# A change to a kernel

A Trainium2 kernel in raw Bass. Each change is traced through the code before it is run; then its result is given, and at the end why.

## The inputs

The reference program's inputs, by name, type and shape:

~~~text
x: float32 [16, 128, 256]
ctx_2048: float32 [16, 128, 512]
g_xattn: float32 [1]
g_ffn: float32 [1]
L0_xattn_Wq: float32 [256, 1024]
L0_xattn_Wkv: float32 [512, 2048]
L0_xattn_null_kv: float32 [2, 64]
L0_xattn_Wout: float32 [1024, 256]
L0_xattn_ln_scale: float32 [256]
L0_xattn_ln_bias: float32 [256]
L0_ffn_w_gate: float32 [768, 256]
L0_ffn_w_up: float32 [768, 256]
L0_ffn_w_down: float32 [256, 768]
~~~

## The kernel

This version passes the check below. Parts that the changes do not touch are left out, as marked.

~~~python
from contextlib import ExitStack
import concourse.bass as bass
from concourse import mybir
ALU = mybir.AluOpType
ACT = mybir.ActivationFunctionType
AX = mybir.AxisListType
F32 = mybir.dt.float32
F32R = mybir.dt.float32r
I16 = mybir.dt.int16
U16 = mybir.dt.uint16
I32 = mybir.dt.int32
P = 128
EPS_LN = 1e-5
EPS_OUT = 1e-6
QMAX = 32767.0
WMAX = 7.0
WBLOCK = 32
MIN_SCALE = 1e-12
RSQRT_MAGIC = 1597463007.0
NEWTON = 3
TERMS = ((0, 0), (0, 1), (1, 0))
def wait(engine, sem, value):
    if not isinstance(value, int) or value > 0:
        engine.wait_ge(sem, value)
class Chain:
    def __init__(self, engine, sem, per):
        self.engine, self.sem, self.per = engine, sem, per
    def start(self, call, done=0):
        self.base, self.k = call * self.per, done
    def count(self, ins):
        self.k += 1
        ins.then_inc(self.sem, 1)
    def wait(self):
        self.engine.wait_ge(self.sem, self.base + self.k)
    def link(self, ins):
        self.count(ins)
        self.wait()
    def end(self):
        assert self.k == self.per, (self.k, self.per)
def gated_cross_attention_ffn(nc, x, ctx, g_xattn, g_ffn, Wq, Wkv, null_kv, Wout, ln_scale, ln_bias,
                              w_gate, w_up, w_down, out):
    B, S, D = x.shape
    C = ctx.shape[2]
    INNER = Wq.shape[1]
    DH = null_kv.shape[1]
    HEADS = INNER // DH
    I = w_gate.shape[0]
    GB = 2
    NG = B // GB
    TG = GB * S
    KD, KC, KF = D // P, C // P, INNER // P
    NS = KF
    KI = I // P
    NT = B * S // P
    QW = S + 2
    NK = S + 1
    NBK = I * D // P // WBLOCK
    SCALE = float(DH) ** -0.5
    PRO = (["X", "Ca", "q0", "Cb", "q2", "q4", "q6", "k0", "k2", "k4", "k6"] +
           ["V00", "V10", "V01", "V11", "X", "Ca", "Cb", "W"])
    PRO_BEFORE = {2: 1, 3: 1, 4: 2, 5: 1, 6: 2, 7: 1, 8: 1, 9: 1}
    PLAN = ([["Q0"], ["Q1"], ["Q2"], ["Q3"], ["Q4"], ["Q5", "V00"], ["Q6", "V10"], ["Q7", "X"]],
            ["V01", "null", "Ca", "V11", "Cb", "W"])
    PLAN_PENULT = ([["Q0"], ["Q1"], ["Q2"], ["Q3"], ["Q4"], ["V00"], ["Q5"], ["Q6"]], ["null", "V10", "W"])
    PLAN_FINAL = ([["V01"], ["V11"], ["Q7", "F0"], ["F1"], ["F2"], ["F3"], ["F4"], ["F5", "F6"]],
                  ["null", "F7", "F8", "W"])
    BODY, PENULT, FINAL = ([u for step in steps + [tail] for u in step if u != "null"]
                           for steps, tail in (PLAN, PLAN_PENULT, PLAN_FINAL))
    LOOPED = NG - 2
    def units(g):
        if isinstance(g, str):
            return PRO, 0
        if isinstance(g, int) and g == NG - 1:
            return FINAL, len(PRO) + LOOPED * len(BODY) + len(PENULT)
        return (PENULT if isinstance(g, int) and g == LOOPED else BODY), g * len(BODY) + len(PRO)
    def plan(g):
        if isinstance(g, int) and g >= LOOPED:
            return (PLAN_PENULT, PLAN_FINAL)[g - LOOPED]
        return PLAN
    def is_split(kind):
        return kind[0] in "XCF"
    def copied(g, pos):
        first = units(g)[1]
        if isinstance(g, str):
            return pos + 1
        if isinstance(g, int) and g == NG - 1:
            return first - (NG - 1) + pos + 1
        return g * (len(BODY) - 1) + len(PRO) + pos + 1
    def low_made(g, pos):
        if isinstance(g, str):
            return sum(map(is_split, PRO[:pos + 1]))
        before = LOOPED if isinstance(g, int) and g > LOOPED else g
        return before * sum(map(is_split, BODY)) + sum(map(is_split, PRO)) + sum(map(is_split, units(g)[0][:pos + 1]))
    def parity(g, pos):
        if isinstance(g, str) or isinstance(g, int):
            return (units(g)[1] + pos) % 2
        return (len(PRO) + pos) % 2
    def feeds(g):
        return not isinstance(g, int) or g < LOOPED
# ... lines 100 to 102 left out
    x2_dram = nc.dram_tensor("x2_scratch", (B, S, D), F32, kind="Internal").ap()
    x2_t = x2_dram.rearrange("b s d -> s b d")
    keep, att, ffn = ExitStack(), ExitStack(), ExitStack()
    with keep:
        stack = [keep]
        def sb(name, shape, dt=F32):
            return stack[0].enter_context(nc.sbuf_tensor(name, shape, dt))
        def sem(name):
            return keep.enter_context(nc.semaphore(name))
        ident = sb("ident", [P, P])
        ones = sb("ones", [1, P])
        gates = sb("gates", [P, 2])
        mean_var = sb("mean_var", [P, NT, 2])
        x2_max = sb("x2_max", [P, NT])
        x2_min = sb("x2_min", [P, NT])
        pause = sb("pause", [P, 1])
        spare = sb("spare", [P, 1])
        small = sb("small", [P, 64])
        stack[0] = att
        wv = [sb(f"wv{i}", [P, KC, INNER], F32R) for i in range(2)]
        craw = sb("craw", [P, GB, C])
        wk = [sb(f"wk{i}", [P, KC, INNER], F32R) for i in range(2)]
        wq = [sb(f"wq{i}", [P, KD, INNER], F32R) for i in range(2)]
        wout = [sb(f"wout{i}", [P, KF, D], F32R) for i in range(2)]
        fraw = sb("fraw", [P, 3, NBK, WBLOCK])
        fint = sb("fint", [P, NBK, WBLOCK], I16)
        fs = sb("fs", [P, 2, NBK])
# ... lines 130 to 150 left out
        pT = sb("pT", [P, 2, 4, P])
# ... lines 152 to 154 left out
        NST = 7
        STW = 1024
        stage = sb("stage", [P, NST, STW])
        nkw = sb("nkw", [P, NS * GB, 2])
        nvm = sb("nvm", [P, KF, HEADS])
        nvr = [sb(f"nvr{i}", [P, KF, HEADS], F32R) for i in range(2)]
        ncol = sb("ncol", [P, 2])
        late.close()
        att.close()
        CH = 1024
        stack[0] = ffn
        early = ExitStack()
        stack[0] = early
        wg = [sb(f"wg{i}", [P, KD, I], F32R) for i in range(2)]
        wu = [sb(f"wu{i}", [P, KD, I], F32R) for i in range(2)]
        early.close()
        stack[0] = ffn
        oI = [sb("oI0", [P, 2, KI, 512], F32R)]
        wd = [sb(f"wd{i}", [P, KI, D], F32R) for i in range(2)]
        early = ExitStack()
# ... lines 175 to 186 left out
        xlast = sb("xlast", [P, 2, 2, D])
        early.close()
        early = ExitStack()
        stack[0] = early
        prod = sb("prod", [P, 2, CH])
        early.close()
        stack[0] = ffn
        xT = [sb(f"xT{i}", [P, KD, B * S], F32R) for i in range(2)]
        gate = sb("gate", [P, KI, B * S])
        NCH = KI * B * S // CH
        HC = CH // 2
        GS = 6
        tgi = sb("tgi", [P, GS, HC], I16)
        tsi = sb("tsi", [P, GS, HC], U16)
        tui = sb("tui", [P, 4, CH], I16)
        early = ExitStack()
        stack[0] = early
        tsg = sb("tsg", [P, 4, HC])
        early.close()
        stack[0] = ffn
        tpi = sb("tpi", [P, 4, CH], I16)
# ... lines 208 to 217 left out
        amax = sb("amax", [P, 4, 2 * 4 * KI])
        ffn.close()
        bank = [keep.enter_context(nc.psum_tensor(f"bank{i}", [P, 512], F32)) for i in range(8)]
        score_bank = [[bank[0], bank[1]], [bank[2], bank[3]]]
        pt_bank, pv_bank = bank[4], bank[5]
        unit_bank = [bank[6], bank[7]]
        stage_in = [sem(f"stage_in{i}") for i in range(NST)]
        wsplit_hi, wsplit_lo = sem("wsplit_hi"), sem("wsplit_lo")
        const_in, const_ready, null_ready = sem("const_in"), sem("const_ready"), sem("null_ready")
        ident_ready, ident_zero = sem("ident_ready"), sem("ident_zero")
        tanh_done = sem("tanh_done")
        x_in, ctx_in, xres_in, x2_out = sem("x_in"), sem("ctx_in"), sem("xres_in"), sem("x2_out")
        xn_ready = sem("xn_ready")
        unit_done, unit_hi, unit_lo, w_free = sem("unit_done"), sem("unit_hi"), sem("unit_lo"), sem("w_free")
        scores_done, max_done, exp_done = sem("scores_done"), sem("max_done"), sem("exp_done")
        rinv_done, norm_done, pnull_done = sem("rinv_done"), sem("norm_done"), sem("pnull_done")
        pt_done, pt_copied, null_hi = sem("pt_done"), sem("pt_copied"), sem("null_hi")
        pv_done, ot_hi, ot_lo = sem("pv_done"), sem("ot_hi"), sem("ot_lo")
        ln1_chain, ln2_chain, ln3_chain, prep_chain = (sem("ln1_chain"), sem("ln2_chain"), sem("ln3_chain"),
                                                       sem("prep_chain"))
        xgb_ready, x2_ready, x2_stats = sem("xgb_ready"), sem("x2_ready"), sem("x2_stats")
        fint_ready, fw_ready = sem("fint_ready"), sem("fw_ready")
        fraw_in = [sem(f"fraw_in{i}") for i in range(3)]
        x2all_in = sem("x2all_in")
        fchain, gm_t, gm_1, gm_b = sem("fchain"), sem("gm_t"), sem("gm_1"), sem("gm_b")
        scale_ready = sem("scale_ready")
        xi_ready, xf_ready, xt_done, xt_hi, xt_lo = (sem("xi_ready"), sem("xf_ready"), sem("xt_done"),
                                                     sem("xt_hi"), sem("xt_lo"))
        gu_done, gu_out, gu_max = sem("gu_done"), sem("gu_out"), sem("gu_max")
        gi_ready, sg_ready, si_ready, p_ready = sem("gi_ready"), sem("sg_ready"), sem("si_ready"), sem("p_ready")
        pi_scalar, pi_pool = sem("pi_scalar"), sem("pi_pool")
        xaffine, xi_first = sem("xaffine"), sem("xi_first")
        ui_ready, o_ready, oi_ready, oh_ready, ol_ready = (sem("ui_ready"), sem("o_ready"), sem("oi_ready"),
                                                           sem("oh_ready"), sem("ol_ready"))
        ti_ready, tu_ready, fin_scaled = sem("ti_ready"), sem("tu_ready"), sem("fin_scaled")
        down_done, y_ready, y_last = sem("down_done"), sem("y_ready"), sem("y_last")
        xres_ld = [sem(f"xres_ld{i}") for i in range(2)]
        y_out = [sem(f"y_out{i}") for i in range(2)]
        y_out_last, xlast_in = sem("y_out_last"), sem("xlast_in")
        block = keep.enter_context(nc.Block())
        wq_r = Wq.rearrange("(k p) f -> p k f", p=P)
        wkv_r = Wkv.rearrange("(k p) f -> p k f", p=P)
        wout_r = Wout.rearrange("(k p) f -> p k f", p=P)
        pieces = [([w[:, k, :] for w in wq], wq_r[:, k, :], SCALE, None) for k in range(KD)]
        pieces += [([w[:, k, :] for w in wk], wkv_r[:, k, 0:INNER], 1.0, None) for k in range(KC)]
        pieces += [([w[:, k, :] for w in wv], wkv_r[:, k, INNER:], 1.0, None) for k in range(KC)]
        pieces += [([w[:, 4 * j:4 * j + 4, :] for w in wout], wout_r[:, 4 * j:4 * j + 4, :], 1.0, 4) for j in range(2)]
        NPC = len(pieces)
        READY_Q, READY_K, READY_V = KD, KD + KC, KD + 2 * KC
        def stage_view(i, fold):
            s = stage[:, i % NST, :]
            return s if fold is None else s.rearrange("p (a b) -> p a b", a=fold)
        fw_r = [w_gate.rearrange("(j p) h -> p j h", p=P), w_up.rearrange("(j p) h -> p j h", p=P), w_down.rearrange("(j p) i -> p j i", p=P)]
        def unit_view(kind, hl):
            if kind[0] == "Q":
                return qk[:, int(kind[1]), :, 0:S]
            if kind[0] in "qk":
                c, a = int(kind[1]), GB * "qk".index(kind[0])
                return qk[:, c:c + 2, a:a + GB, 0:S]
            if kind[0] == "V":
                b, h = int(kind[1]), int(kind[2])
                return v[:, b, 4 * h:4 * h + 4, :].rearrange("p c d -> p (c d)")
            if kind == "X":
                return xnT[hl][:, :, :]
            if kind[0] == "C":
                b = "ab".index(kind[1])
                return ctxT[hl][:, :, b * S:(b + 1) * S]
            i = int(kind[1])
            m, r = i // 3, i % 3
            if m < 2:
                return (wg, wu)[m][hl][:, :, 2 * r * P:(2 * r + 2) * P]
            return wd[hl][:, 2 * r:2 * r + 2, :]
        def unit_psum(kind, bk):
            if kind[0] == "Q":
                return bk[:, :].rearrange("p (a s) -> p a s", s=S)
            if kind[0] in "qk":
                return bk[:, :].rearrange("p (c a s) -> p c a s", c=2, s=S)
            if kind[0] == "V":
                return bk[:, :]
            if kind[0] == "C":
                return bk[:, :].rearrange("p (a s) -> p a s", s=S)
            return bk[:, :].rearrange("p (a s) -> p a s", s=2 * P)
        def gate_piece(n):
            return gate[:, n % KI, n // KI * HC:(n // KI + 1) * HC]
        def by_vector(q):
            return q % 4 == 3
        def pool_made(q):
            return sum(not by_vector(i) for i in range(q + 1))
        def magnitude_by_scalar(q):
            return q % 3 != 0
        def up_piece(n):
            return up[:, n % KI, n // KI * HC:(n // KI + 1) * HC]
        def ui(n):
            return tui[:, n % 4 // 2, n % 2 * HC:(n % 2 + 1) * HC]
        def oint(n):
            return tui[:, 2 + n % 4 // 2, n % 2 * HC:(n % 2 + 1) * HC]
        @block.sync
        def _(sp):
            sp.dma_start(xa[:, :, :], x_t[:, 0:GB, :]).then_inc(x_in, 16)
            for i, (_, src, _, fold) in enumerate(pieces):
                if i >= NST:
                    sp.wait_ge(wsplit_lo, i - NST + 1)
                sp.dma_start(stage_view(i, fold), src).then_inc(stage_in[i % NST], 16)
                if i == READY_Q - 1:
                    sp.dma_start(craw[:, :, :], ctx_t[:, 0:GB, :]).then_inc(ctx_in, 16)
# ... lines 323 to 328 left out
            for m in range(3):
                sp.dma_start(fraw[:, m, :, :].rearrange("p n w -> p (n w)").rearrange(
                    "p (j h) -> p j h", j=(KI, KI, 2)[m]), fw_r[m]).then_inc(fraw_in[m], 16)
            def group_dma(g):
                if feeds(g):
                    sp.wait_ge(unit_done, g * len(BODY) + len(PRO) - 3)
                    sp.dma_start(xa[:, :, :], x_t[:, bass.ds((g + 2) * GB, GB), :]).then_inc(x_in, 16)
                    sp.wait_ge(unit_done, g * len(BODY) + len(PRO) - 1)
                    sp.dma_start(craw[:, :, :], ctx_t[:, bass.ds((g + 2) * GB, GB), :]).then_inc(ctx_in, 16)
                if not (isinstance(g, int) and g == 0):
                    sp.wait_ge(x2_ready, g)
                    sp.dma_start(x2_t[:, bass.ds((g - 1) * GB, GB), :], y[:, :, :]).then_inc(x2_out, 16)
                sp.dma_start(xr[:, :, :], x_t[:, bass.ds(g * GB, GB), :]).then_inc(xres_in, 16)
            group_dma(0)
# ... lines 343 to 347 left out
            sp.wait_ge(x2_out, 16 * (NG - 1))
            sp.dma_start(x2all[:, 0:(NG - 1) * GB, :], x2_t[:, 0:(NG - 1) * GB, :]).then_inc(x2all_in, 16)
            sp.wait_ge(x2_ready, NG)
            sp.dma_start(x2_t[:, (NG - 1) * GB:, :], x2all[:, (NG - 1) * GB:, :]).then_inc(x2_out, 16)
            sp.wait_ge(x2_out, 16 * NG)
            sp.wait_ge(xi_ready, NT // 2 - 1)
            def load_residual(t):
                sp.dma_start(xres[:, t % 2, :, :], x2_t[:, 2 * t:2 * t + 2, :]).then_inc(xres_ld[t % 2], 16)
            load_residual(0)
            load_residual(1)
            sp.wait_ge(gu_out, 8 * KI)
            sp.dma_start(xlast[:, :, :, :].rearrange("p t b d -> p (t b) d"), x2_t[:, NT - 4:, :]).then_inc(xlast_in, 16)
            for t in range(NT // 2):
                o = out_t[:, 2 * t:2 * t + 2, :]
                if t < 6:
                    sp.wait_ge(y_ready, t + 1)
                    sp.dma_start(o, yout[:, t % 2, :, :]).then_inc(y_out[t % 2], 16)
                else:
                    sp.wait_ge(y_last, t - 5)
                    sp.dma_start(o, xlast[:, t % 2, :, :]).then_inc(y_out_last, 16)
                if t + 2 < NT // 2 - 2:
                    load_residual(t + 2)
# ... lines 370 to 375 left out
            def unit_read(g, pos):
                if is_split(units(g)[0][pos]):
                    pe.wait_ge(unit_lo, low_made(g, pos))
                else:
                    pe.wait_ge(unit_hi, copied(g, pos))
# ... lines 381 to 474 left out
            def scores(g, c):
                if isinstance(g, int) and g == NG - 1 and f"Q{c}" in FINAL:
                    unit_read(g, FINAL.index(f"Q{c}"))
                wait(pe, exp_done, g * NS + c - 1)
                for b in range(GB):
                    for h in range(2):
                        rows = slice(h * DH, (h + 1) * DH)
                        last = mm(score_bank[c % 2][h][:, b * QW:b * QW + QW], qk[rows, c, b, 0:S],
                                  qk[rows, c, GB + b, 0:QW], start=True, stop=True)
                last.then_inc(scores_done, 1)
            def prob_transposes(g, c):
                pe.wait_ge(norm_done, g * NS + c + 1)
                wait(pe, pt_copied, g * (NS + 1) + c)
                for u in range(4):
                    last = nc.tensor.transpose(pt_bank[:, u * P:(u + 1) * P], probs[:, c % 2, u, 0:S], ident[:, :])
                last.then_inc(pt_done, 1)
            def null_transposes(g):
                wait(pe, pnull_done, g * NS + NS)
                wait(pe, pt_copied, g * (NS + 1) + NS)
                for b in range(GB):
                    last = nc.tensor.transpose(pt_bank[0:HEADS, b * S:(b + 1) * S], pnull[:, b, :], ident[:, :])
                last.then_inc(pt_done, 1)
            def values(g, c):
                wait(pe, pt_copied, g * (NS + 1) + c + 1)
                wait(pe, ot_lo, g * NS + c)
                for b in range(GB):
                    for h in range(2):
                        rows = slice(h * DH, (h + 1) * DH)
                        last = mm(pv_bank[rows, b * S:(b + 1) * S], v[:, b, c, rows],
                                  pT[:, c % 2, 2 * h + b, :], start=True, stop=True)
                last.then_inc(pv_done, 1)
# ... lines 506 to 536 left out
            def global_max(n):
                pe.wait_ge(gm_t, 2 * n + 1)
                nc.tensor.transpose(bank[0][0:1, 0:P], small[:, 0:1], ident[:, :]).then_inc(gm_1, 1)
                pe.wait_ge(gm_t, 2 * n + 2)
                mm(bank[1][:, 0:1], ones[:, :], small[0:1, 1:2], start=True, stop=True).then_inc(gm_b, 1)
            def x_transposes(t):
                pe.wait_ge(xf_ready, t + 1)
                if t >= 2:
                    pe.wait_ge(xt_lo, t - 1)
                for k in range(KD):
                    for b in range(2):
                        last = nc.tensor.transpose(unit_bank[t % 2][:, (2 * k + b) * P:(2 * k + b + 1) * P],
                                                   xf[:, t % 2, b, k * P:(k + 1) * P], ident[:, :])
                last.then_inc(xt_done, 1)
# ... lines 551 to 591 left out
            def high(dst, src, scale=1.0):
                return nc.scalar.activation(dst, src, act_copy, scale=scale)
            def split(g, pos):
                seq, first = units(g)
                kind = seq[pos]
                if kind == "W" and not isinstance(g, str):
                    return
                act.wait_ge(unit_done, first + pos + 1)
                if kind == "W":
                    high(wnull[0][:, :], unit_bank[parity(g, pos)][0:HEADS, 0:D]).then_inc(unit_hi, 1)
                else:
                    high(unit_view(kind, 0), unit_psum(kind, unit_bank[parity(g, pos)])).then_inc(unit_hi, 1)
# ... lines 604 to 617 left out
            def out_high(g, c):
                wait(act, pv_done, g * NS + c + 1)
                high(oT[0][:, c, :], pv_bank[:, 0:TG]).then_inc(ot_hi, 1)
# ... lines 621 to 664 left out
            def x_float(t):
                act.wait_ge(xi_ready if t else xi_first, max(t, 1))
                if t >= 2:
                    act.wait_ge(xt_done, t - 1)
                high(xf[:, t % 2, :, :], xi[:, t % 2, :, :]).then_inc(xf_ready, 1)
            def x_high(t):
                act.wait_ge(xt_done, t + 1)
                high(xT[0][:, :, t * TG:(t + 1) * TG],
                     unit_bank[t % 2][:, :].rearrange("p (k s) -> p k s", k=KD)).then_inc(xt_hi, 1)
            def gu(m, n):
                tg, j = n // KI, n % KI
                q = m * 4 * KI + n
                act.wait_ge(gu_done, q + 1)
                nc.scalar.activation((gate, up)[m][:, j, tg * 512:(tg + 1) * 512], bank[2 + q % 4][:, :],
                                     act_copy).then_inc(gu_out, 1)
# ... lines 680 to 699 left out
            def sigmoid(q):
                n = HC if q < 4 * KI else 1
                act.wait_ge(gi_ready, q + 1)
                if q >= 4 and by_vector(q - 4):
                    act.wait_ge(p_ready, q - 3)
                elif q >= 4:
                    act.wait_ge(si_ready, pool_made(q - 4))
                nc.scalar.activation(tsg[:, q % 4, 0:n], tgi[:, q % GS, 0:n], ACT.Sigmoid,
                                     scale=small[:, 10:11]).then_inc(sg_ready, 1)
# ... lines 709 to 728 left out
            def up_integers(n):
                if n >= 4:
                    act.wait_ge(oi_ready, n - 3)
                nc.scalar.activation(ui(n), up_piece(n), act_copy, scale=small[:, 12:13]).then_inc(tu_ready, 1)
            def finish(t):
                act.wait_ge(down_done, 2 * t + 2)
                if t >= 2:
                    act.wait_ge(y_out[t % 2], 16 * (t // 2))
                for b in range(2):
                    last = high(yout[:, t % 2, b, :], bank[(2 * t + b) % 8][:, 0:D], small[:, 20:21])
                last.then_inc(fin_scaled, 1)
# ... lines 740 to 756 left out
        def _(dve):
            V = nc.vector
            def low(dst, src, hi, f=1.0):
                if f == 1.0:
                    return V.tensor_tensor(dst, src, hi.bitcast(F32), ALU.subtract)
                return V.scalar_tensor_tensor(out=dst, in0=src, scalar=f, in1=hi.bitcast(F32), op0=ALU.mult,
                                              op1=ALU.subtract)
            def rsqrt_start(link, var, r, eps):
                link(V.tensor_scalar(r[1], var, eps, None, ALU.add))
                link(V.tensor_scalar(r[0].bitcast(I32), r[1].bitcast(I32), -0.5, RSQRT_MAGIC, ALU.mult, ALU.add))
                newton(link, r)
            def newton(link, r):
                link(V.scalar_tensor_tensor(out=r[2], in0=r[0], scalar=-0.5, in1=r[0], op0=ALU.mult, op1=ALU.mult))
                link(V.tensor_tensor(r[2], r[2], r[1], ALU.mult))
                link(V.scalar_tensor_tensor(out=r[0], in0=r[2], scalar=1.5, in1=r[0], op0=ALU.add, op1=ALU.mult))
            def rsqrt_end(link, r):
                for _ in range(NEWTON - 1):
                    newton(link, r)
            def settle():
                V.memset(pause[:, :], 0.0)
            NRS = 2 + 3 * NEWTON
# ... lines 778 to 780 left out
            def ln_stats(n):
                dve.wait_ge(x_in, (n + 1) * 16)
                ln1.start(n)
                for b in range(GB):
                    last = V.bn_stats(bn[:, b, :], xa[:, b, :])
                ln1.link(last)
                settle()
                for b in range(GB):
                    last = V.bn_aggr(mv[:, b, :], bn[:, b, :])
                ln1.link(last)
            def ln_rstd():
                r = [rs[:, i, :] for i in range(3)]
                rsqrt_start(ln1.link, mv[:, 0:2, 1], r, EPS_LN)
                rsqrt_end(ln1.link, r)
                ln1.end()
            def ln_apply():
                for b in range(GB):
                    last = V.tensor_scalar(xa[:, b, :], xa[:, b, :], mv[:, b, 0:1], rs[:, 0, b:b + 1],
                                           ALU.subtract, ALU.mult)
                last.then_inc(xn_ready, 1)
            def split(g, pos):
                kind = units(g)[0][pos]
                bk = unit_bank[parity(g, pos)]
                if kind == "W" and isinstance(g, str):
                    dve.wait_ge(unit_hi, copied(g, pos))
                    low(wnull[1][:, :], bk[0:HEADS, 0:D], wnull[0][:, :]).then_inc(w_free, 1)
                elif is_split(kind):
                    dve.wait_ge(unit_hi, copied(g, pos))
                    low(unit_view(kind, 1), unit_psum(kind, bk), unit_view(kind, 0)).then_inc(unit_lo, 1)
# ... lines 810 to 833 left out
            def attention_rstd(g):
                ln2.start(g, 2)
                rsqrt_start(ln2.link, mv[:, 2:4, 1], [rs[:, 4 + i, :] for i in range(3)], EPS_OUT)
            def attention_norm(g, dst):
                rsqrt_end(ln2.link, [rs[:, 4 + i, :] for i in range(3)])
                ln2.end()
                dve.wait_ge(w_free, g + 2)
                dve.wait_ge(xgb_ready, g + 1)
                for b in range(GB):
                    last = V.scalar_tensor_tensor(out=dst[:, b, :], in0=dst[:, b, :], scalar=rs[:, 4, b:b + 1],
                                                  in1=xr[:, b, :], op0=ALU.mult, op1=ALU.add)
                last.then_inc(x2_ready, 1)
            def x2_statistics(g, src):
                dve.wait_ge(x2_ready, g + 1)
                settle()
# ... lines 849 to 857 left out
                V.tensor_copy(mean_var[:, bass.ds(g * GB, GB), :], mv[:, 2:4, :]).then_inc(x2_stats, 1)
            def x2_range(g, src):
                V.tensor_reduce(x2_max[:, bass.ds(g * GB, GB)], src, AX.X, ALU.max)
                V.tensor_reduce(x2_min[:, bass.ds(g * GB, GB)], src, AX.X, ALU.min).then_inc(x2_stats, 1)
            def maxima(g, c):
                dve.wait_ge(scores_done, g * NS + c + 1)
                for h in range(2):
                    last = V.tensor_reduce(nmax[:, c % 2, 2 * h:2 * h + 2],
                                           score_bank[c % 2][h][:, 0:GB * QW].rearrange(
                                               "p (b s) -> p b s", b=GB)[:, :, 0:NK],
                                           AX.X, ALU.max, negate=True)
                last.then_inc(max_done, 1)
            def inverse_sums(g, c):
                wait(dve, exp_done, g * NS + c + 1)
                V.reciprocal(rinv[:, c % 2, :], rowsum[:, c % 2, :]).then_inc(rinv_done, 1)
            def prob_copy(g, c):
                dve.wait_ge(pt_done, g * (NS + 1) + c + 1)
                V.tensor_copy(pT[:, c % 2, :, :], pt_bank[:, :].rearrange("p (u s) -> p u s", u=4)).then_inc(pt_copied, 1)
            def null_low(g):
                dve.wait_ge(null_hi, g + 1)
                low(nullT[1][:, :], pt_bank[0:HEADS, 0:TG], nullT[0][:, :]).then_inc(pt_copied, 1)
            def out_low(g, c):
                dve.wait_ge(ot_hi, g * NS + c + 1)
                low(oT[1][:, c, :], pv_bank[:, 0:TG], oT[0][:, c, :]).then_inc(ot_lo, 1)
            def weight_scales(m):
                dve.wait_ge(fraw_in[m], 16)
                wait(dve, fw_ready, m)
                w = fraw[:, m, :, :]
                V.tensor_reduce(fs[:, 0, :], w, AX.X, ALU.max, apply_absolute_value=True).then_inc(fchain, 1)
                dve.wait_ge(fchain, 3 * m + 1)
                V.tensor_scalar(fs[:, 0, :], fs[:, 0, :], 1.0 / WMAX, MIN_SCALE, ALU.mult, ALU.max).then_inc(fchain, 1)
                dve.wait_ge(fchain, 3 * m + 2)
                V.reciprocal(fs[:, 1, :], fs[:, 0, :]).then_inc(fchain, 1)
                dve.wait_ge(fchain, 3 * m + 3)
            def weight_integers(m):
                bc = fs[:, 1, :].rearrange("p (n o) -> p n o", o=1).to_broadcast([P, NBK, WBLOCK])
                V.tensor_tensor(fint[:, :, :], fraw[:, m, :, :], bc, ALU.mult).then_inc(fint_ready, 1)
            def weight_values(m):
                bc = fs[:, 0, :].rearrange("p (n o) -> p n o", o=1).to_broadcast([P, NBK, WBLOCK])
                dve.wait_ge(fint_ready, m + 1)
                V.tensor_tensor(fraw[:, m, :, :], fint[:, :, :], bc, ALU.mult).then_inc(fw_ready, 1)
            V.memset(ones[:, :], 1.0)
            V.memset(nkw[:, :, :], 0.0).then_inc(prep_chain, 1)
            V.memset(nvm[:, :, :], 0.0).then_inc(prep_chain, 1)
            ln_stats(0)
            ln_rstd()
            ln_apply()
            npos = [0]
            def constants():
                dve.wait_ge(tanh_done, 1)
                dve.wait_ge(prep_chain, 2)
                V.tensor_scalar(gs[:, :], gs[:, :], gates[:, 0:1], None, ALU.mult)
                V.tensor_scalar(gb[:, :], gb[:, :], gates[:, 0:1], None, ALU.mult).then_inc(const_ready, 1)
                V.tensor_scalar(nkw[:, :, 0:1], nkw[:, :, 0:1], ncol[:, 0:1], None, ALU.add)
                diag = nvm[:, :, :].rearrange("p k h -> p (k h)")
                for h in range(2):
                    rows = slice(h * DH, (h + 1) * DH)
                    d = diag[rows, h:h + (HEADS + 2) * (KF - 1) + 1:HEADS + 2]
                    last = V.tensor_scalar(d, d, ncol[rows, 1:2], None, ALU.add)
                last.then_inc(prep_chain, 1)
                dve.wait_ge(prep_chain, 3)
                V.tensor_copy(qk[:, :, GB:2 * GB, S:QW],
                              nkw[:, :, :].rearrange("p (c b) t -> p c b t", b=GB)).then_inc(null_ready, 1)
                V.tensor_copy(nvr[0][:, :, :], nvm[:, :, :]).then_inc(prep_chain, 1)
                dve.wait_ge(prep_chain, 4)
                low(nvr[1][:, :, :], nvm[:, :, :], nvr[0][:, :, :]).then_inc(null_ready, 1)
            for i, (dst, _, f, fold) in enumerate(pieces):
# ... lines 925 to 1012 left out
            def link(ins):
                fc[0] += 1
                ins.then_inc(fchain, 1)
                dve.wait_ge(fchain, fc[0])
            def s1(i):
                return small[:, i:i + 1]
            def global_max(n):
                dve.wait_ge(gm_1, n + 1)
                V.reduce_max(small[0:1, 1:2], bank[0][0:1, 0:P], AX.X).then_inc(gm_t, 1)
                dve.wait_ge(gm_b, n + 1)
            dve.wait_ge(x2_stats, 2 * NG)
            r = [rs3[:, i, :] for i in range(3)]
# ... lines 1025 to 1029 left out
            link(V.tensor_tensor(fa[:, 0, :], fa[:, 0, :], rs3[:, 0, :], ALU.mult))
            V.reduce_max(s1(0), fa[:, 0, :], AX.X).then_inc(gm_t, 1)
            global_max(0)
            link(V.tensor_scalar(s1(4), bank[1][:, 0:1], 1.0 / QMAX, MIN_SCALE, ALU.mult, ALU.max))
            link(V.reciprocal(s1(5), s1(4)))
            link(V.tensor_scalar(fa[:, 2, :], rs3[:, 0, :], s1(5), None, ALU.mult))
            link(V.scalar_tensor_tensor(out=fa[:, 3, :], in0=mean_var[:, :, 0], scalar=-1.0, in1=fa[:, 2, :],
                                        op0=ALU.mult, op1=ALU.mult))
            V.memset(pause[:, :], 0.0).then_inc(xaffine, 1)
            dve.wait_ge(x2all_in, 16)
            for b in range(2):
                last = V.tensor_scalar(xi[:, 0, b, :], x2all[:, b, :], fa[:, 2, b:b + 1], fa[:, 3, b:b + 1],
                                       ALU.mult, ALU.add)
            last.then_inc(xi_first, 1)
            def x_low(t):
                dve.wait_ge(xt_hi, t + 1)
                low(xT[1][:, :, t * TG:(t + 1) * TG], unit_bank[t % 2][:, :].rearrange("p (k s) -> p k s", k=KD),
                    xT[0][:, :, t * TG:(t + 1) * TG]).then_inc(xt_lo, 1)
            def gu_maximum(m, n):
                tg, j = n // KI, n % KI
                q = m * 4 * KI + n
                dve.wait_ge(gu_out, q + 1)
                src = (gate, up)[m][:, j, tg * 512:(tg + 1) * 512]
                if m == 0:
                    V.tensor_reduce(amax[:, 0, n:n + 1], src, AX.X, ALU.max)
                    return V.tensor_reduce(amax[:, 0, 4 * KI + n:4 * KI + n + 1], src, AX.X, ALU.min, negate=True)
                return V.tensor_reduce(amax[:, 1, n:n + 1], src, AX.X, ALU.max, apply_absolute_value=True)
            def scale_column(src):
                V.reduce_max(s1(0), src, AX.X).then_inc(gm_t, 1)
            def scale_row(n):
                dve.wait_ge(gm_1, n + 1)
                V.reduce_max(small[0:1, 1:2], bank[0][0:1, 0:P], AX.X).then_inc(gm_t, 1)
            def scale_values(n, factor_q, s, r, factor):
                dve.wait_ge(gm_b, n + 1)
                link(V.tensor_scalar(s1(s), bank[1][:, 0:1], factor_q, MIN_SCALE, ALU.mult, ALU.max))
                link(V.reciprocal(s1(3), s1(s)))
                V.tensor_scalar(s1(r), s1(3), factor, None, ALU.mult).then_inc(scale_ready, 1)
            def scale(n, src, factor_q, s, r, factor):
                scale_column(src)
                scale_row(n)
                scale_values(n, factor_q, s, r, factor)
# ... lines 1071 to 1078 left out
                    x_low(4 + 2 * (n // KI))
                    x_low(5 + 2 * (n // KI))
            link(last)
            link(V.reduce_max(s1(6), amax[:, 0, 0:4 * KI], AX.X))
            scale(1, amax[:, 0, :], s1(7), 10, 11, s1(4))
            link(V.tensor_scalar(s1(14), s1(10), 1.0 / 65536.0, None, ALU.mult))
            link(V.tensor_scalar(s1(8), s1(14), 1.0 / QMAX, None, ALU.mult))
            gate_c = gate[:, :, :].rearrange("p j t -> p (j t)")
            up_c = up[:, :, :].rearrange("p j t -> p (j t)")
            ahead = 6
            for q in range(ahead):
                gu_maximum(1, q).then_inc(gu_max, 1)
            for q in range(4 * KI):
                if by_vector(q):
                    dve.wait_ge(sg_ready, q + 1)
                    link(V.tensor_scalar(tsi[:, q % GS, :], tsg[:, q % 4, :], 65536.0, None, ALU.mult))
                else:
                    dve.wait_ge(si_ready, pool_made(q))
                V.tensor_tensor_reduce(gate_piece(q), tgi[:, q % GS, :], tsi[:, q % GS, :], -1.0, 0.0,
                                       ALU.mult, ALU.max, amax[:, 2, q:q + 1]).then_inc(p_ready, 1)
                if q + ahead < 4 * KI:
                    gu_maximum(1, q + ahead).then_inc(gu_max, 1)
                if q == 4 * KI - 4:
                    dve.wait_ge(gu_max, 4 * KI)
# ... lines 1103 to 1114 left out
            for q in range(NCH):
                dve.wait_ge(ui_ready, q + 1)
                wait(dve, o_ready, q - 1)
                if magnitude_by_scalar(q):
                    dve.wait_ge(pi_scalar, sum(magnitude_by_scalar(i) for i in range(q + 1)))
                    V.tensor_tensor_reduce(prod[:, q % 2, :], tpi[:, q % 4, :], tui[:, q % 4, :], 1.0, 0.0,
                                           ALU.mult, ALU.max, amax[:, 3, q:q + 1]).then_inc(o_ready, 1)
                else:
                    dve.wait_ge(pi_pool, q // 3 + 1)
                    link(V.tensor_tensor(prod[:, q % 2, :], tpi[:, q % 4, :], tui[:, q % 4, :], ALU.mult))
                    V.tensor_reduce(amax[:, 3, q:q + 1], prod[:, q % 2, :], AX.X, ALU.max,
                                    apply_absolute_value=True).then_inc(o_ready, 1)
            dve.wait_ge(o_ready, NCH)
            scale(4, amax[:, 3, 0:NCH], s1(9), 18, 19, s1(17))
            V.tensor_scalar(s1(20), s1(18), gates[:, 1:2], None, ALU.mult).then_inc(scale_ready, 1)
            dve.wait_ge(scale_ready, 5)
            def o_integers(n):
                dve.wait_ge(ti_ready, n + 1)
                dve.wait_ge(tu_ready, n + 1)
                wait(dve, ol_ready, n - 3)
                V.scalar_tensor_tensor(out=oint(n), in0=tgi[:, n % GS, :], scalar=s1(19), in1=ui(n), op0=ALU.mult,
                                       op1=ALU.mult).then_inc(oi_ready, 1)
            for n in range(2):
                o_integers(n)
            for n in range(4 * KI):
                tg, j = n // KI, n % KI
                if n + 2 < 4 * KI:
                    o_integers(n + 2)
                dve.wait_ge(oh_ready, n + 1)
                low(oI[1][:, tg % 2, j, :], oint(n), oI[0][:, tg % 2, j, :]).then_inc(ol_ready, 1)
            for t in range(6, 8):
                dve.wait_ge(down_done, 2 * t + 2)
                dve.wait_ge(xlast_in, 16)
                for b in range(2):
                    last = V.scalar_tensor_tensor(out=xlast[:, t % 2, b, :], in0=bank[(2 * t + b) % 8][:, 0:D],
                                                  scalar=s1(20), in1=xlast[:, t % 2, b, :], op0=ALU.mult, op1=ALU.add)
                last.then_inc(y_last, 1)
        @block.gpsimd
        def _(pool):
            G = nc.gpsimd
            row = lambda a: a.rearrange("(o n) -> o n", o=1)
            G.memset(ident[:, :], 0.0).then_inc(ident_zero, 1)
            pool.wait_ge(ident_zero, 1)
            G.affine_select(out=ident[:, :], in_=ident[:, :], compare_op=ALU.not_equal, fill=1.0, base=0,
                            pattern=[[-1, P]], channel_multiplier=1).then_inc(ident_ready, 1)
            pool.dma_start(gates[:, 0:1], row(g_xattn).to_broadcast([P, 1])).then_inc(const_in, 16)
            pool.dma_start(gates[:, 1:2], row(g_ffn).to_broadcast([P, 1])).then_inc(const_in, 16)
# ... lines 1162 to 1166 left out
            def normalise(g, c):
                pool.wait_ge(rinv_done, g * NS + c + 1)
                G.tensor_tensor(probs[:, c % 2, :, 0:S], probs[:, c % 2, :, 0:S],
                                rinv[:, c % 2, :].rearrange("p (u o) -> p u o", o=1).to_broadcast([P, 4, S]),
                                ALU.mult).then_inc(norm_done, 1)
                if c == 0 and not (isinstance(g, int) and g == 0):
                    wait(pool, pt_done, g * (NS + 1))
                G.tensor_tensor(pnull[:, :, 2 * c:2 * c + 2].rearrange("p b h -> p h b"),
                                probs[:, c % 2, :, S].rearrange("p (h b) -> p h b", h=2),
                                rinv[:, c % 2, :].rearrange("p (h b) -> p h b", h=2), ALU.mult).then_inc(pnull_done, 1)
            normalise(0, 0)
            pool.wait_ge(const_ready, 1)
            def group(g):
                for c in range(1, NS):
                    if c == 6:
                        pool.wait_ge(xres_in, 16 * (g + 1))
                        G.tensor_tensor(xr[:, :, :], xr[:, :, :],
                                        gb[:, :].rearrange("p (o d) -> p o d", o=1).to_broadcast([P, GB, D]),
                                        ALU.add).then_inc(xgb_ready, 1)
                    normalise(g, c)
                if not (isinstance(g, int) and g == NG - 1):
                    normalise(g + 1, 0)
# ... lines 1189 to 1192 left out
            group(NG - 1)
            pool.wait_ge(xaffine, 1)
            pool.wait_ge(x2all_in, 16)
            for t in range(1, NT // 2):
                if t >= 2:
                    pool.wait_ge(xf_ready, t - 1)
                for b in range(2):
                    n = 2 * t + b
                    last = G.tensor_scalar(xi[:, t % 2, b, :], x2all[:, n, :], fa[:, 2, n:n + 1], fa[:, 3, n:n + 1],
                                           ALU.mult, ALU.add)
                last.then_inc(xi_ready, 1)
            gate_c = gate[:, :, :].rearrange("p j t -> p (j t)")
            up_c = up[:, :, :].rearrange("p j t -> p (j t)")
            pool.wait_ge(scale_ready, 1)
            def gate_integers(q):
                if q >= GS:
                    pool.wait_ge(p_ready, q - GS + 1)
                n, src = (HC, gate_piece(q)) if q < 4 * KI else (1, small[:, 6:7])
                G.tensor_scalar(tgi[:, q % GS, 0:n], src, small[:, 11:12], 1.0, ALU.mult, ALU.mult).then_inc(gi_ready, 1)
            def sigmoid_integers(q):
                n = HC if q < 4 * KI else 1
                pool.wait_ge(sg_ready, q + 1)
                G.tensor_scalar(tsi[:, q % GS, 0:n], tsg[:, q % 4, 0:n], 65536.0, 1.0, ALU.mult,
                                ALU.mult).then_inc(si_ready, 1)
            for q in range(4):
                gate_integers(q)
            for q in range(4 * KI + 1):
                if not by_vector(q):
                    sigmoid_integers(q)
                if q + 4 <= 4 * KI:
                    gate_integers(q + 4)
            pool.wait_ge(scale_ready, 3)
            for q in range(0, NCH, 3):
                if q >= 4:
                    pool.wait_ge(o_ready, q - 3)
                G.tensor_scalar(tpi[:, q % 4, :], gate_c[:, q * CH:(q + 1) * CH], small[:, 16:17], -1.0,
                                ALU.mult, ALU.mult).then_inc(pi_pool, 1)
            def finish(t):
                pool.wait_ge(fin_scaled, t + 1)
                pool.wait_ge(xres_ld[t % 2], 16 * (t // 2 + 1))
                G.tensor_tensor(yout[:, t % 2, :, :], yout[:, t % 2, :, :], xres[:, t % 2, :, :],
                                ALU.add).then_inc(y_ready, 1)
            for n in range(4 * KI):
                tg, j = n // KI, n % KI
                if n >= GS:
                    pool.wait_ge(oi_ready, n - GS + 1)
                G.tensor_scalar(tgi[:, n % GS, :], gate_piece(n), small[:, 16:17], -1.0, ALU.mult,
                                ALU.mult).then_inc(ti_ready, 1)
                if tg >= 2 and j in (3, 5):
                    finish(2 * tg - 5 + j // 2)
            for t in range(4, 6):
                finish(t)
_INS = ['x', 'ctx_2048', 'g_xattn', 'g_ffn', 'L0_xattn_Wq', 'L0_xattn_Wkv', 'L0_xattn_null_kv', 'L0_xattn_Wout',
        'L0_xattn_ln_scale', 'L0_xattn_ln_bias', 'L0_ffn_w_gate', 'L0_ffn_w_up', 'L0_ffn_w_down']
def kernel(**inputs):
# ... lines 1248 to 1253 left out
    for name in _INS:
        a = _np.ascontiguousarray(inputs[name])
        arrays[f"in_{name}"] = a
        args.append(nc.dram_tensor(f"in_{name}", a.shape, _mybir.dt.from_np(a.dtype), kind="ExternalInput").ap())
    shape = arrays["in_x"].shape
    args.append(nc.dram_tensor("out_0", shape, _mybir.dt.float32, kind="ExternalOutput").ap())
# ... lines 1260 to 1262 left out
~~~

## The check

Each version is built for the chip and then run in the instruction-level simulator with its race detector on. The run must end, and the outputs must be finite and agree with the reference within bounds. A version can fail by a data race, a semaphore race, a deadlock, NaN or inf, wrong values, a read of memory that it has not written, or a refusal by the build. The simulator fills memory that was never written with NaN and refuses most reads of bytes that still belong to an earlier tile.

## Change 1, to the kernel above

~~~diff
--- before.py
+++ after.py
@@ -304,7 +304,7 @@
         def pool_made(q):
             return sum(not by_vector(i) for i in range(q + 1))
         def magnitude_by_scalar(q):
-            return q % 3 != 0
+            return q % 4 != 0
         def up_piece(n):
             return up[:, n % KI, n // KI * HC:(n // KI + 1) * HC]
         def ui(n):
~~~

### Trace

1. The diff has one hunk. `magnitude_by_scalar(q)` changes from `q % 3 != 0` to `q % 4 != 0`. In the printed code it is called in the vector loop `for q in range(NCH)`, both for the branch and for the `pi_scalar` count. It touches slots `tpi[:, q % 4, :]`, semaphores `pi_scalar`, `pi_pool` and `o_ready`, and the buffers `prod` and `amax[:, 3, ...]`. The scalar engine's producer of `tpi` is in left-out lines.

2. Sizes. `unit_bank` holds `2*KD*P` = 512 columns, so KD = 2 and D = 256. The unit `wd[hl][:, 2 * r:2 * r + 2, :]` with r up to 2 gives KI = 6. The output loop over `NT // 2` with `t < 6` and `range(6, 8)` gives NT = 16, so B*S = 2048. Then NCH = 6*2048/1024 = 12.

3. Which chunks does GpSimd make? The printed loop is `for q in range(0, NCH, 3)`, so q = 0, 3, 6, 9. This literal 3 is not derived from the changed helper. It writes slots `tpi[:, 0]`, `[:, 3]`, `[:, 2]`, `[:, 1]`, and increments `pi_pool` to 1, 2, 3, 4. Its waits are `scale_ready` 3 once, then `o_ready` 3 for q = 6 and 6 for q = 9. For q = 3 there is no wait inside the loop.

4. Which chunks does the vector engine now take from GpSimd? The `else` branch runs for q = 0, 4, 8, with `dve.wait_ge(pi_pool, q // 3 + 1)`, which gives 1, 2, 3. Before, it ran for 0, 3, 6, 9 with waits 1, 2, 3, 4, matching the producer exactly. The two lists now agree only at q = 0.

5. First trips. At q = 0 the wait `pi_pool` 1 covers slot 0. At q = 1 and 2 the waits are `pi_scalar` 1 and 2. At q = 3, `magnitude_by_scalar(3)` is now true, so the wait is `pi_scalar` >= 3, and `V.tensor_tensor_reduce(prod[:, 1, :], tpi[:, 3, :], tui[:, 3, :], ...)` reads slot 3.

6. Is GpSimd's write of slot 3 for q = 3 ordered with that read? The write is announced only by `pi_pool` reaching 2. At this point the vector engine has seen only `pi_pool` >= 1; its wait for 2 comes at q = 4, after the read has been issued. In the other direction, GpSimd waits for nothing from the vector engine before q = 3. The waits `ui_ready` and `o_ready` q - 1 = 2 concern the up integers and the vector engine's own results. A `pi_scalar` wait could carry the order only if the scalar engine itself waited on GpSimd's q = 3 write. The only printed increments this write makes are on `pi_pool`, and the printed waits on that semaphore are the vector engine's. No printed line closes the pair.

7. The scalar side, in both possible shapes. If it follows the helper, it makes q = 1, 2, 3, 5, 6, 7, 9, 10, 11, and its write of `tpi[:, 3]` for q = 3 also meets GpSimd's write of the same slot, a write against a write. If it instead keeps a literal 3, it makes 8 chunks, while the vector engine's last count at q = 11 is 9, so a hang would follow later. The race of step 6 does not depend on this choice.

8. Middle trip, q = 4. The wait `pi_pool` 2 is met by GpSimd's q = 3. With the helper shape, neither engine makes chunk 4, so `tpi[:, 0]` still holds chunk 0's integers. The product with `tui[:, 0]` for chunk 4 is wrong and could move `amax[:, 3, 4]`. The slot was written at q = 0, so this is not a read of unwritten bytes. Chunk 8 is the same.

9. Does anything hang before then in the helper shape? GpSimd's q = 6 needs `o_ready` 3, met by the vector engine's q = 0 to 2; q = 9 needs 6, met after q = 5, whose own waits ask for nothing beyond `pi_pool` 2. At q = 8 the wait `pi_pool` 3 is met by GpSimd's q = 6. With `scale_ready` 3 unchanged, GpSimd proceeds. The printed waits can all be met.

10. Another place: GpSimd's q = 6 write of slot 2 waits only for `o_ready` 3, and the vector engine's read at q = 6 waits on `pi_scalar` 5 without `pi_pool` 3. The same hole occurs at q = 9, slot 1.

11. Weighing. The unordered access to `tpi[:, 3, :]` exists on every schedule and comes first. Stale products in chunks 4 and 8 come later and may be hidden by the maximum over all chunks. A hang needs the less likely scalar shape and comes only near q = 11. The forecast is a data race, on slot 3 of `tpi`.

Verdict before the run: it fails with a data race (chance of passing: 3 in 100).

### Result

The version failed with a data race.

~~~text
RaceCondition: Single-core race (core 0)
WRITE(tpi) without proper synchronization with prior op WRITE(tpi) which is Activation instruction #568, but this WRITE is only synchronized with Activation instructions through #561.
Prior Instruction I-3493 : ACT Activation out=[dt.int16@tpi_set+3072:[[4096, 128], [1, 1024]]] in=[dt.float32@gate_set+3072:[[12288, 128], [1, 1024]], 0, dt.float32@small_set+16:[[64, 128], [1, 1]], 0] func=ActivationFunctionType.Abs  update:S[pi_scalar]++1
Current Instruction I-5282 :  PL TensorScalarPtr out=[dt.int16@tpi_set+3072:[[4096, 128], [1, 1024]]] in=[dt.float32@gate_set+3072:[[12288, 128], [1, 1024]], dt.float32@small_set+16:[[64, 128], [1, 1]], -1] op0=AluOpType.mult reverse0=False op1=AluOpType.mult reverse1=False apply_transpose=False is_tensor_scalar_addr=False is_scalar_tensor_tensor=False is_tensor_tensor_scan=False negate_second_output=False  update:S[pi_pool]++1
~~~

## Trying a fix

Step 7, helper shape. Activation #568 (`I-3493`) and GpSimd's `I-5282` both write `tpi` at +3072, slot 3, from chunk 3; GpSimd is ordered only through #561. Its literal 3 must follow the new split into chunks 0, 4 and 8; the vector's `q // 3 + 1` already gives 1, 2, 3 there and is rewritten to match.

~~~diff
--- before.py
+++ after.py
@@ -1121,5 +1121,5 @@
                                            ALU.mult, ALU.max, amax[:, 3, q:q + 1]).then_inc(o_ready, 1)
                 else:
-                    dve.wait_ge(pi_pool, q // 3 + 1)
+                    dve.wait_ge(pi_pool, q // 4 + 1)
                     link(V.tensor_tensor(prod[:, q % 2, :], tpi[:, q % 4, :], tui[:, q % 4, :], ALU.mult))
                     V.tensor_reduce(amax[:, 3, q:q + 1], prod[:, q % 2, :], AX.X, ALU.max,
@@ -1223,5 +1223,5 @@
                     gate_integers(q + 4)
             pool.wait_ge(scale_ready, 3)
-            for q in range(0, NCH, 3):
+            for q in range(0, NCH, 4):
                 if q >= 4:
                     pool.wait_ge(o_ready, q - 3)
~~~

GpSimd then makes chunks 0, 4 and 8, all in slot 0, and the vector engine waits for `pi_pool` 1, 2 and 3. Rewrites of slot 0 wait for `o_ready` 1 and 5, which follow the reads of chunks 0 and 4 and can be met. The three `pi_pool` increments match. The risk is a left-out line in the scalar engine's producer, or in the preparation of `tui`, that keeps the old period of three. Chance of passing: 88 in 100.

The patched version passed the check.

The pass bears out the cause: each chunk of `tpi` has one producer and the vector engine waits on it. It cures the fault and keeps `q % 4 != 0`; GpSimd makes three chunks where it made four. The two edits were run together, and the patched version was not run on a chip. The printed lines show no further place to mend.

## Why change 1 failed

The rule, from the message: two writes of the same bytes by different engines need an ordering. Before the change no chunk had two writers, because `q % 3 != 0` and `range(0, NCH, 3)` gave every chunk a single owner.

A chip would be exposed too: the Trainium skill's architecture overview calls unsynchronised access by parallel engines a real hazard. How far the output would move there was not measured.

The trace in hindsight. The forecast of a data race was right. Step 3 decided it by listing GpSimd's fixed chunks. Step 7 named the reported pair, write against write, as one of two shapes; the scalar loop was left out, and the result settles that it follows the helper. Step 6 made the vector read the leading pair; that read is also unprotected, but the message does not name it.

Step 6 is false in "GpSimd waits for nothing from the vector engine before q = 3": `pool.wait_ge(scale_ready, 3)` waits for vector increments, as step 3 had noted. This wait does not order slot 3. Step 8's stale chunks 4 and 8 were not reached by the failing run. The patched version does not have them, since GpSimd now makes both.

To carry over. When a helper decides which engine makes a chunk, check every loop that enumerates the same partition with a literal, here `range(0, NCH, 3)` and `q // 3 + 1`, so that each chunk has exactly one producer and its consumer waits on that producer.
